# A change to a kernel

A Trainium2 kernel in raw Bass. Each change is traced through the code before it is run; then its result is given, and at the end why.

## The inputs

The reference program's inputs, by name, type and shape:

~~~text
x: float32 [16, 64, 256]
ctx_2048: float32 [16, 64, 256]
mask_BxS2_bk0: bool [16, 64]
L0_attn_Wq: float32 [256, 256]
L0_attn_Wk: float32 [256, 256]
L0_attn_Wv: float32 [256, 256]
L0_attn_Wo: float32 [256, 256]
L0_ffn_w_router: float32 [8, 256]
L0_ffn_wg: float32 [8, 640, 256]
L0_ffn_wu: float32 [8, 640, 256]
L0_ffn_wd: float32 [8, 256, 640]
L0_ffn_sg: float32 [2, 640, 256]
L0_ffn_su: float32 [2, 640, 256]
L0_ffn_sd: float32 [2, 256, 640]
L1_attn_Wq: float32 [256, 256]
L1_attn_Wk: float32 [256, 64]
L1_attn_Wv: float32 [256, 64]
L1_attn_Wo: float32 [256, 256]
L1_attn_lam: float32 [16]
L1_ffn_router_w: float32 [16, 256]
L1_ffn_expert_bias: float32 [16]
L1_ffn_gate_proj: float32 [16, 256, 224]
L1_ffn_up_proj: float32 [16, 256, 224]
L1_ffn_down_proj: float32 [16, 224, 256]
~~~

## The kernel

This version passes the check below. Parts that the changes do not touch are left out, as marked.

~~~python
from contextlib import ExitStack
import numpy as np
import concourse.bass as bass
from concourse import mybir
F32 = mybir.dt.float32
F32R = mybir.dt.float32r
BF16 = mybir.dt.bfloat16
U8 = mybir.dt.uint8
ALU = mybir.AluOpType
ACT = mybir.ActivationFunctionType
AX = mybir.AxisListType.X
P = 128
BATCH, SEQ, D = 16, 64, 256
TOKENS = BATCH * SEQ
TILES = TOKENS // P
# ... lines 16 to 20 left out
KV = 4
JP = 2
# ... lines 23 to 28 left out
E1, I1, TOP1 = 16, 224, 4
# ... lines 30 to 36 left out
MORE1 = (TOKENS * TOP1 - E1) // P
BLOCKS1 = FIXED1 + MORE1
REGION1 = TOKENS // P
SPARE1 = E1 * REGION1
# ... lines 41 to 46 stand in the diff
K_ALL = 621
R_BLK, R_UP, R_ALL = 0, 48, 176
A_QK, A_V, A_O, A_R = 0, 512, 768, 1024
A_ALL = 1032
W_QK, W_V, W_O, W_R = 0, 320, 384, 640
W_ALL = 656
def end_program(nc, semaphores):
    nc.clear_and_free_semaphores(semaphores)
# ... lines 55 to 57 left out
        self.eng, self.sem, self.per_round = eng, sem, per_round
    def start(self, i, n=0):
        self.base, self.n = i * self.per_round, n
    def done(self, ins):
        ins.then_inc(self.sem, 1)
        self.n += 1
    def wait(self):
        self.eng.wait_ge(self.sem, self.base + self.n)
    def end(self):
        assert self.n == self.per_round, (self.n, self.per_round)
def bc(ap, axis, n):
    ap = ap.unsqueeze(axis)
    shape = list(ap.shape)
    shape[axis] = n
    return ap.broadcast_to(shape)
def decoder_kernel(nc, x, consts, routing, w_attn0, ctx_rows, ctx_cols, ctx_lhs, blank_values, mask, w_shared0, w_routed0, w_attn1, lam, bias1, w_ffn1,
                   out, ctx_dram, blank_ctx, rows0_dram, y0_dram, rows1_dram, y1_dram):
    with ExitStack() as whole:
        X = whole.enter_context(nc.sbuf_tensor("X", [P, TILES, D], F32))
        K = whole.enter_context(nc.sbuf_tensor("K", [P, K_ALL], F32))
        KR = whole.enter_context(nc.sbuf_tensor("KR", [P, R_ALL], F32))
        ps = whole.enter_context(nc.psum_tensor("ps", [P, 8, 512], F32))
        dest0 = whole.enter_context(nc.sbuf_tensor("dest0", [P, TOP0, TILES], mybir.dt.int32))
        wk0 = whole.enter_context(nc.sbuf_tensor("wk0", [P, TOP0, TILES], F32))
        with nc.sbuf_tensor("XN", [P, TILES, D], F32) as XN, \
                nc.sbuf_tensor("xh", [P, C, TOKENS], F32R) as xh, \
                nc.sbuf_tensor("xl", [P, C, TOKENS], F32R) as xl, \
                nc.sbuf_tensor("logits0", [P, TILES, E0], F32) as logits0, ExitStack() as early:
            raw0 = [early.enter_context(nc.sbuf_tensor(f"raw0{n}", [P, WC0], F32)) for n in range(W_SLOTS0)]
            w0_loaded = [nc.alloc_semaphore(f"w0_loaded{n}") for n in range(W_SLOTS0)]
            attention0(nc, x, consts, routing, w_attn0, ctx_rows, ctx_cols, mask, X, XN, xh, xl, K, KR, ps, logits0, rows0_dram,
                       rows1_dram, w_shared0, raw0, w0_loaded)
            routed_experts(nc, "f0", w_shared0, w_routed0, rows0_dram, y0_dram, X, XN, xh, xl, K, KR, ps, logits0, dest0, wk0,
                           raw0, w0_loaded, ctx_rows, ctx_dram, blank_ctx)
        eb1 = whole.enter_context(nc.sbuf_tensor("eb1", [P, MORE1], mybir.dt.int32))
        rb1 = whole.enter_context(nc.sbuf_tensor("rb1", [P, MORE1], mybir.dt.int32))
# ... lines 94 to 102 stand in the diff
    semaphores = []
    with ctx:
        def sb(name, shape, dt=F32):
            return ctx.enter_context(nc.sbuf_tensor("a_" + name, shape, dt))
        def slots(name, shape, dt=F32):
            return [sb(f"{name}{s}", shape, dt) for s in range(2)]
        def sem(name):
            semaphores.append(nc.alloc_semaphore("a_" + name))
            return semaphores[-1]
        W = sb("W", [P, C, A_ALL])
        idb = sb("idb", [P, P], BF16)
        causal = sb("causal", [P, SEQ], BF16)
# ... lines 115 to 120 left out
        blank = sb("blank", [P, REGION1, ROW1])
# ... lines 122 to 142 left out
        xs = slots("xs", [P, P])
# ... lines 144 to 147 left out
        x_loaded = [sem(f"x_loaded{h}") for h in range(2)]
        w_loaded = sem("w_loaded")
# ... lines 150 to 197 left out
        block = ctx.enter_context(nc.Block())
        ident = K[:, K_ID:K_ID + P]
# ... lines 200 to 202 left out
        def bank(s, n):
# ... lines 204 to 207 left out
        def _(sp):
            sp.dma_start(K[:], consts).then_inc(k_loaded, 16)
            sp.dma_start(X[:, 0:2], x[:, 0:2]).then_inc(x_loaded[0], 16)
            sp.dma_start(W[:], w_attn).then_inc(w_loaded, 16)
            sp.dma_start(X[:, 2:TILES], x[:, 2:TILES]).then_inc(x_loaded[1], 16)
            sp.dma_start(KR[:], routing).then_inc(mask_loaded, 16)
# ... lines 214 to 221 left out
            sp.dma_start(rows_dram.rearrange("(b p) d -> p b d", p=P), bc(empty[:], 1, BLOCKS0)).then_inc(rows_cleared, 16)
# ... lines 223 to 226 left out
            sp.dma_start(rows1_dram[SPARE1], blank[:, 0]).then_inc(regions_cleared, 16)
# ... lines 228 to 239 left out
        def _(pool):
# ... lines 241 to 243 left out
            nc.gpsimd.memset(blank[:, :, D + E1:ROW1], 2 * FAR).then_inc(blank_set, 1)
# ... lines 245 to 280 left out
        def _(dve):
            step = Steps(dve, dve_step, 0)
            step.start(0)
            def set_masks():
                nc.vector.tensor_copy(idb[:], ident)
                nc.vector.tensor_copy(causal[:], K[:, K_CAUSAL:K_CAUSAL + SEQ]).then_inc(causal_set, 1)
# ... lines 287 to 301 left out
            def take(t):
                if t is None:
                    return
                if t == 0:
                    dve.wait_ge(k_loaded, 16)
                    dve.wait_ge(x_loaded[0], 16)
                if t == 2:
                    dve.wait_ge(x_loaded[1], 16)
# ... lines 310 to 322 left out
            def place_k(t, c):
# ... lines 324 to 328 left out
                nc.vector.tensor_tensor(
                    Kbd[s][:, c].rearrange("p b (h k) -> p b h k", h=CH), bc(kT[:, c], 2, CH),
                    bc(bc(K[:, K_H16:K_H16 + CH], 1, B2), 3, SEQ), ALU.mult).then_inc(k_placed, 1)
# ... lines 332 to 348 left out
            def add_attention(t):
# ... lines 350 to 352 left out
                nc.vector.tensor_tensor(X[:, t, :], bank(t % 2, 0)[:, 0:D], X[:, t, :], ALU.add).then_inc(x_added, 1)
                dve.wait_ge(x_added, t + 1)
                normalise(t, 1)
            def x_shift(t):
# ... lines 357 to 365 left out
                nc.vector.tensor_reduce(xm[s][:, 0:1], xs[s][:], AX, ALU.max, negate=True).then_inc(x_max_ready, 1)
# ... lines 367 to 406 left out
        def _(act):
            def apply_norm(t, k):
# ... lines 409 to 413 left out
                nc.scalar.activation(to, X[:, t, :], ACT.Identity, bias=shift_by[k][s][:], scale=rstd[k][s][:]).then_inc(xn_ready[k], 1)
# ... lines 415 to 434 left out
            def keep_qT(t):
# ... lines 436 to 439 left out
                nc.scalar.copy(qT[s][:], bank(s, 0)[:, 0:D].rearrange("p (c t) -> p c t", c=C)).then_inc(qT_ready, 1)
# ... lines 441 to 446 left out
            def keep_pT(t, h):
# ... lines 448 to 451 left out
                nc.scalar.copy(PT[s][:, 4 * h:4 * h + 4, :], bank(s, h).rearrange("p (h q) -> p h q", h=4)).then_inc(pT_ready[h], 1)
            def keep_aT(t):
# ... lines 454 to 457 left out
                nc.scalar.copy(aT[s][:], bank(s, 2)[:, 0:D].rearrange("p (c t) -> p c t", c=C)).then_inc(aT_ready, 1)
            def x_exps(t):
# ... lines 460 to 463 left out
                nc.scalar.activation(xs[s][:], xs[s][:], ACT.Exp, bias=xm[s][:, 0:1], accum_out=xm[s][:, 1:2]).then_inc(x_exp_ready, 1)
# ... lines 465 to 501 left out
        def _(pe):
# ... lines 503 to 516 left out
            def project(t):
# ... lines 518 to 520 left out
                if t == 0:
                    pe.wait_ge(w_loaded, 16)
# ... lines 523 to 640 left out
    end_program(nc, semaphores)
def routed_experts(nc, tag, w_shared, w_routed, rows_dram, y_dram, X, XN, xh, xl, K, KR, ps, logits, dest, wk, raw, w_loaded,
                   ctx_rows, ctx_dram, blank_ctx):
    ctx = ExitStack()
    semaphores = list(w_loaded)
# ... lines 646 to 652 left out
    R_SLOTS, X_SLOTS = 3, 6
# ... lines 654 to 660 left out
    with ctx:
        def sb(name, shape, dt=F32):
            return ctx.enter_context(nc.sbuf_tensor(f"{tag}_{name}", shape, dt))
        def sem(name):
            semaphores.append(nc.alloc_semaphore(f"{tag}_{name}"))
            return semaphores[-1]
# ... lines 667 to 681 left out
        after = sb("after", [P, BLOCKS0, E0])
# ... lines 683 to 688 left out
        eb = sb("eb", [P, BLOCKS0], mybir.dt.int32)
# ... lines 690 to 699 left out
        xs = [sb(f"xs{n}", [P, D]) for n in range(X_SLOTS)]
# ... lines 701 to 729 left out
        scattered = sem("scattered")
        rg_loaded = [sem(f"rg_loaded{n}") for n in range(R_SLOTS)]
        rd_loaded = [sem(f"rd_loaded{n}") for n in range(R_SLOTS)]
        xs_loaded = [sem(f"xs_loaded{n}") for n in range(X_SLOTS)]
# ... lines 734 to 753 left out
        def _(sp):
            for j in range(W_SLOTS, SHARED_CHUNKS):
                sp.wait_ge(wh_ready, j - W_SLOTS + 1)
                sp.wait_ge(wl_ready, j - W_SLOTS + 1)
                sp.dma_start(raw[j % W_SLOTS][:], w_shared[j]).then_inc(w_loaded[j % W_SLOTS], 16)
# ... lines 759 to 769 left out
            def load_rows(b):
                if b >= X_SLOTS:
                    sp.wait_ge(x_turned, b - X_SLOTS + 1)
                sp.dma_start(xs[b % X_SLOTS][:], rows_dram[b * P:(b + 1) * P]).then_inc(xs_loaded[b % X_SLOTS], 16)
            def store_block(b):
                sp.wait_ge(y_kept, b + 1)
                sp.dma_start(y_dram[b * P:(b + 1) * P], ys[b % 2][:]).then_inc(y_stored[b % 2], 16)
# ... lines 777 to 780 left out
            sp.wait_ge(scattered, 16 * TILES * TOP0)
            for b in range(X_SLOTS):
                load_rows(b)
            for b in range(BLOCKS0):
# ... lines 785 to 790 left out
                if b == CTX_AT:
                    sp.wait_ge(row_set, 1)
                    for n in range(SB):
                        sp.dma_start(blank_ctx[:, n], row_of[:].bitcast(F32)).then_inc(blank_stored, 16)
                if b == CTX_AT + CTX_PARTS:
                    sp.wait_ge(ctx_high, CTX_PARTS)
                    sp.dma_start(ctx_dram[0].rearrange("t p d -> p t d"), chigh[:].bitcast(F32)).then_inc(ctx_stored, 16)
                    sp.wait_ge(ctx_low, CTX_PARTS)
                    sp.dma_start(ctx_dram[1].rearrange("t p d -> p t d"), craw[:]).then_inc(ctx_stored, 16)
# ... lines 800 to 804 left out
        def _(pool):
            nc.gpsimd.memset(ones[:], 1.0).then_inc(ones_set, 1)
            pool.wait_ge(slots_ready, 1)
            for t in range(TILES):
                for k in range(TOP0):
                    pool.indirect_dma_start(rows_dram, bass.IndirectOffsetOnAxis(ap=dest[:, k, t:t + 1], axis=0), XN[:, t, :], None
                                            ).then_inc(scattered, 16)
        @block.scalar
        def _(act):
            def split(j):
                act.wait_ge(w_loaded[j % W_SLOTS], 16 * (j // W_SLOTS + 1))
# ... lines 816 to 844 left out
            for u in range(RU):
                if u % PER == 0 and CTX_AT <= u // PER < CTX_AT + CTX_PARTS:
                    high_ctx(u // PER - CTX_AT)
                if u == PER:
                    act.wait_ge(row_cleared, 1)
                    nc.scalar.copy(row_of[96:100], bc(K[96:100, K_ONE4:K_ONE4 + G4], 2, D)).then_inc(row_set, 1)
# ... lines 851 to 856 left out
        def _(dve):
# ... lines 858 to 867 left out
            tri = K[:, K_TRI0:K_TRI0 + E0 * E0].rearrange("p (e f) -> p e f", f=E0)
# ... lines 869 to 874 left out
            def compare():
                other, own = bc(scores[:], 2, E0), bc(scores[:], 3, E0)
# ... lines 877 to 1006 left out
            for t in range(TILES):
                dve.wait_ge(turned, t + 1)
                nc.vector.tensor_tensor(X[:, t, :], ps[:, t % 4, 0:D], X[:, t, :], ALU.add).then_inc(x_added, 1)
        @block.tensor
        def _(pe):
# ... lines 1012 to 1070 left out
            def turn_x(b):
                pe.wait_ge(xs_loaded[b % X_SLOTS], 16 * (b // X_SLOTS + 1))
                if b >= 1:
                    pe.wait_ge(x_kept, b)
                for c in range(C):
                    mm = nc.tensor.transpose(ps[:, 6, c * P:(c + 1) * P], xs[b % X_SLOTS][:, c * P:(c + 1) * P], ident)
# ... lines 1077 to 1121 left out
                for c in range(C):
                    part = oT[c][t // 4][:, (t % 4) * P:(t % 4 + 1) * P]
                    mm = nc.tensor.transpose(ps[:, t % 4, c * P:(c + 1) * P], part, ident)
                mm.then_inc(turned, 1)
# ... lines 1126 to 1132 stand in the diff
    BLK = 2 * KV
    SC = (HD // 2) ** -0.5
    XSC = 8.0 ** -0.5
    QROWS, KROWS = 96, 96 + G4
# ... lines 1137 to 1140 left out
    FIRST, RETS, OUT = 3, 5, 7
# ... lines 1142 to 1146 left out
    assert sorted(M_TURN + G_TURN) == list(range(TURNS))
    with ctx:
        def sb(name, shape, dt=F32):
            return ctx.enter_context(nc.sbuf_tensor("b_" + name, shape, dt))
        def slots(name, shape, dt=F32):
            return [sb(f"{name}{s}", shape, dt) for s in range(2)]
        def sem(name):
            semaphores.append(nc.alloc_semaphore("b_" + name))
            return semaphores[-1]
        W = sb("W", [P, C, W_ALL])
        idb = sb("idb", [P, P], BF16)
        sel = sb("sel", [P, SB, 2, 3, 32], F32R)
        causal = sb("causal", [P, SEQ], BF16)
# ... lines 1160 to 1167 left out
        above = sb("above", [P, E1, E1])
        equal = sb("equal", [P, E1, E1])
# ... lines 1170 to 1173 left out
        hit = slots("hit", [P, TOP1, E1])
        slot_at = slots("slot_at", [P, E1])
        destf = slots("destf", [P, TOP1])
        dest = slots("dest", [P, TOP1], mybir.dt.int32)
        row = slots("row", [P, ROW1])
# ... lines 1179 to 1186 left out
        big = sb("big", [P, E1, REGION1 - 1])
        square = sb("square", [P, E1, E1])
        after = sb("after", [P, MORE1, E1])
# ... lines 1190 to 1207 left out
        Kbd = slots("Kbd", [P, BLK, SEQ])
        Vbd = slots("Vbd", [P, B2, 2, 2 * HD])
        mx = slots("mx", [P, UNITS * BLK])
# ... lines 1211 to 1246 left out
        read_cross = sem("read_cross")
# ... lines 1248 to 1285 left out
        compared = sem("compared")
        ranked = sem("ranked")
# ... lines 1288 to 1294 left out
        dest_ready = sem("dest_ready")
        scattered = [sem(f"scattered{s}") for s in range(2)]
        block_step = sem("block_step")
        block = ctx.enter_context(nc.Block())
        ident = K[:, K_ID:K_ID + P]
# ... lines 1300 to 1305 left out
        def _(sp):
            sp.dma_start(W[:], w_attn).then_inc(loaded, 16)
            sp.dma_start(biast[:], bc(bias, 0, P)).then_inc(loaded, 16)
            for jj in range(2):
                sp.dma_start(lamt[jj * SEQ:(jj + 1) * SEQ], bc(lam[jj], 0, SEQ)).then_inc(loaded, 16)
            def load_v(t, s):
                sp.dma_start(vraw[s][:], ctx_lhs[t]).then_inc(ctx_loaded[s], 16)
            def place_ctx(t, s):
                for n, part in enumerate((0, 1, 0)):
                    for g in range(G4):
                        rows = slice(32 * n + 8 * g, 32 * n + 8 * g + 8)
                        src = ctx_dram[part, t].rearrange("(b g r) n -> g r b n", b=SB, g=G4)[g]
                        sp.dma_start(Cx[s][rows, :, g, :].bitcast(F32), src).then_inc(ctx_placed[s], 16)
            sp.wait_ge(gathered[0], 16 * TOP0)
            for s in range(2):
                sp.dma_start(Cx[s][:].bitcast(F32), blank_ctx).then_inc(cx_blank[s], 16)
                sp.dma_start(VT[s][:], blank_values).then_inc(vt_blank[s], 16)
# ... lines 1323 to 1329 left out
                    load_v(i * 2 + s, s)
                    sp.wait_ge(ret_ready, i * 2 + s - 1)
                    place_ctx(i * 2 + s, s)
            for n in range(W_SLOTS1):
# ... lines 1334 to 1339 stand in the diff
            step.start(0)
            nc.gpsimd.memset(half[:], -0.5)
            nc.gpsimd.memset(ones[:], 1.0).then_inc(ones_set, 1)
            def gather(t):
                for k in range(TOP0):
                    pool.indirect_dma_start(yg[t][k][:], None, y_dram, bass.IndirectOffsetOnAxis(ap=y_dest[:, k, t:t + 1], axis=0)
# ... lines 1346 to 1380 left out
            def normalise_diff(t, b):
                if t is None:
                    return
                s, u = t % 2, slice(b * JP, (b + 1) * JP)
                pool.wait_ge(relu_ready, t * B2 + b + 1)
                pool.wait_ge(dsum_ready, t * B2 + b + 1)
# ... lines 1387 to 1393 stand in the diff
                step.done(nc.gpsimd.tensor_tensor(equal[:], equal[:], tri, ALU.mult))
                step.wait()
                nc.gpsimd.tensor_tensor(above[:], above[:], equal[:], ALU.add).then_inc(ranked, 1)
            def scatter(t):
# ... lines 1398 to 1400 left out
                pool.wait_ge(dest_ready, t + 1)
                for k in range(TOP1):
                    pool.indirect_dma_start(rows_dram.rearrange("b p d -> (b p) d"),
                                            bass.IndirectOffsetOnAxis(ap=dest[t % 2][:, k:k + 1], axis=0), row[t % 2][:], None
                                            ).then_inc(scattered[t % 2], 16)
# ... lines 1406 to 1433 left out
        def _(dve):
# ... lines 1435 to 1437 left out
            def set_masks():
                nc.vector.tensor_copy(idb[:], ident)
                nc.vector.tensor_copy(causal[:], K[:, K_CAUSAL:K_CAUSAL + SEQ]).then_inc(mask_set, 1)
            def set_selectors():
# ... lines 1442 to 1446 left out
                nc.vector.tensor_copy(upper[:], KR[:, R_UP:R_UP + P])
# ... lines 1448 to 1451 left out
            def add_rows(t):
                dve.wait_ge(gathered[t], 16 * TOP0)
                for k in range(TOP0):
                    ins = nc.vector.scalar_tensor_tensor(out=X[:, t, :], in0=yg[t][k][:], scalar=wk[:, k, t:t + 1], in1=X[:, t, :],
# ... lines 1456 to 1466 left out
            def take(t):
                if t is not None:
                    dve.wait_ge(rows_added, t + 1)
                    normalise(X[:, t, :], t % 2, 0)
            def rope(t):
# ... lines 1472 to 1476 left out
                nc.vector.tensor_tensor(qk[s][:].rearrange("p (h d) -> p h d", d=HD), src.rearrange("p (h d) -> p h d", d=HD),
                                        bc(K[:, K_COS1:K_COS1 + HD], 1, HEADS + KV), ALU.mult)
                q4 = src.rearrange("p (h e d) -> p h e d", e=2, d=HD // 2)
                sin = bc(K[:, K_SIN1:K_SIN1 + HD], 1, HEADS + KV).rearrange("p h (e d) -> p h e d", e=2)
                r4 = rot[s][:].rearrange("p (h e d) -> p h e d", e=2, d=HD // 2)
                nc.vector.tensor_tensor(r4, q4[:, :, ::-1, :], sin, ALU.mult).then_inc(rope_parts, 1)
            def place_k(t):
# ... lines 1484 to 1486 left out
                nc.vector.tensor_tensor(Kbd[t % 2][:], bc(ps[:, 1, 0:SEQ], 1, BLK), bc(K[:, K_B8:K_B8 + BLK], 2, SEQ),
                                        ALU.mult).then_inc(k_placed, 1)
            def shift(t, k):
# ... lines 1490 to 1494 left out
                m = mx[s][:, u * BLK:(u + 1) * BLK]
# ... lines 1496 to 1525 left out
            def add_attention(t):
# ... lines 1527 to 1529 left out
                nc.vector.tensor_tensor(X[:, t, :], ps[:, 1, 0:D], X[:, t, :], ALU.add).then_inc(x_added, 1)
                dve.wait_ge(x_added, t + 1)
                normalise(X[:, t, :], t % 2, 1)
            def query_rows(t):
# ... lines 1534 to 1537 left out
                nc.vector.tensor_scalar(xq[:], X[:, t, :], mv[s][:, 0:1], rstd[s][:], ALU.subtract, ALU.mult).then_inc(xn_ready[1], 1)
# ... lines 1539 to 1544 left out
            def maxima(t, k):
# ... lines 1546 to 1548 left out
                nc.vector.tensor_reduce(smax[t % 2][:, k // C, k % C, :], ps[:, FIRST:FIRST + 2, :].rearrange("p u (g n) -> p (u g) n", g=2),
                                        AX, ALU.max, negate=True).then_inc(s_max, 1)
            def add_cross(t):
# ... lines 1552 to 1556 left out
                nc.vector.tensor_tensor(crossed[:], ps[:, OUT, 0:D], rden[:], ALU.mult).then_inc(read_cross, 1)
                dve.wait_ge(read_cross, t + 1)
                step.done(nc.vector.tensor_tensor(X[:, t, :], crossed[:], X[:, t, :], ALU.add))
                step.wait()
                normalise(X[:, t, :], 2, 2)
            def place(t):
# ... lines 1563 to 1565 left out
                step.done(nc.vector.tensor_tensor(hit[s][:], hit[s][:], bc(slot_at[s][:], 1, TOP1), ALU.mult))
# ... lines 1567 to 1569 left out
                nc.vector.tensor_copy(dest[s][:], destf[s][:]).then_inc(dest_ready, 1)
            def take_slots(t):
                dve.wait_ge(prefixed, t + 1)
                nc.vector.tensor_tensor(slot_at[t % 2][:], ps[:, t % 2, 0:E1], K[:, K_REG:K_REG + E1], ALU.add).then_inc(slots_read, 1)
                place(t)
            def take_logits(t):
# ... lines 1576 to 1580 left out
                if 0 < t < TILES - 1:
                    dve.wait_ge(prefixed, t)
                    nc.vector.tensor_tensor(slot_at[1 - s][:], ps[:, OUT, D:D + E1], K[:, K_REG:K_REG + E1], ALU.add).then_inc(slots_read, 1)
# ... lines 1584 to 1587 left out
            def expert_probs(t):
# ... lines 1589 to 1596 left out
                other, mine = bc(probs[s][:], 1, E1), bc(probs[s][:], 2, E1)
                nc.vector.tensor_tensor(above[:], other, mine, ALU.is_gt)
                nc.vector.tensor_tensor(equal[:], other, mine, ALU.is_equal).then_inc(compared, 1)
            def pick(t):
# ... lines 1601 to 1607 stand in the diff
                step.wait()
                nc.vector.tensor_copy(chosen[:, t * E1:(t + 1) * E1], picked[s][:]).then_inc(chosen_ready, 1)
                step.done(nc.vector.tensor_tensor(kept[s][:], probs[s][:], picked[s][:], ALU.mult))
                step.wait()
                step.done(nc.vector.tensor_reduce(total[s][:], kept[s][:], AX, ALU.add))
                nc.vector.tensor_tensor(hit[s][:], bc(rank[s][:], 1, TOP1), bc(KR[:, R_BLK:R_BLK + TOP1], 2, E1),
# ... lines 1614 to 1616 left out
                nc.vector.tensor_scalar(row[s][:, D + E1:ROW1], rank[s][:], float(TOKENS), K[:, K_TOK + t:K_TOK + t + 1],
# ... lines 1618 to 1620 left out
            def assign_blocks():
                b_steps.start(0)
                dve.wait_ge(counted, 1)
                iota = KR[:, R_BLK:R_BLK + E1]
                nc.vector.tensor_tensor(own[:, 0:FIXED1], bc(iota, 2, FIXED1), bc(iota, 1, FIXED1), ALU.is_equal)
                b_steps.done(nc.vector.tensor_scalar(share[:], ps[:, 2, 0:E1], 1.0 / P, None, ALU.mult))
                b_steps.wait()
                b_steps.done(nc.vector.tensor_tensor(big[:], bc(share[:], 2, REGION1 - 1), bc(KR[:, R_BLK + 1:R_BLK + REGION1], 1, E1), ALU.is_gt))
# ... lines 1629 to 1631 left out
                tri = K[:, K_TRI1:K_TRI1 + E1 * E1].rearrange("p (e f) -> p e f", f=E1)
                nc.vector.tensor_scalar(skip[:], extra[:], -1.0, float(REGION1), ALU.mult, ALU.add)
                b_steps.done(nc.vector.tensor_tensor(square[:], bc(extra[:], 1, E1), tri, ALU.mult))
# ... lines 1635 to 1639 left out
                b_steps.done(nc.vector.tensor_tensor(after[:], bc(upto[:], 1, MORE1), bc(KR[:, R_BLK:R_BLK + MORE1], 2, E1), ALU.is_le))
# ... lines 1641 to 1647 left out
                nc.vector.tensor_copy(eb[:], ebf[:])
                b_steps.done(nc.vector.tensor_tensor(rbf[:], rbf[:], KR[:, R_BLK + 1:R_BLK + 1 + MORE1], ALU.add))
                b_steps.wait()
                nc.vector.tensor_scalar(rb[:], rbf[:], float(SPARE1), None, ALU.min)
                nc.vector.tensor_tensor(own[:, FIXED1:BLOCKS1], bc(ebf[:], 2, E1), bc(iota, 1, MORE1), ALU.is_equal)
# ... lines 1653 to 1704 left out
        def _(act):
            def apply_norm(t, k):
# ... lines 1707 to 1710 left out
                if k == 2 and t >= 2:
                    act.wait_ge(scattered[t % 2], 16 * TOP1 * (t // 2))
                to = row[t % 2][:, 0:D] if k == 2 else xn[t % 2][:]
                nc.scalar.activation(to, X[:, t, :], ACT.Identity, bias=shift_by[n][:], scale=rstd[n][:]).then_inc(xn_ready[k], 1)
            def keep_xT(t, k):
# ... lines 1716 to 1718 left out
                to, bank = (xT[t % 2], int(t == 1)) if k == 0 else (cT, OUT)
                nc.scalar.copy(to[:], ps[:, bank, 0:D].rearrange("p (c t) -> p c t", c=C)).then_inc(xT_ready[k], 1)
# ... lines 1721 to 1736 left out
            def exps(t, b):
# ... lines 1738 to 1740 left out
                eb = e[t % 2][:, b * JP:(b + 1) * JP].rearrange("p u g h k -> p (u g h k)")
                nc.scalar.activation(eb, eb, ACT.Exp, scale=SC).then_inc(exp_ready, 1)
# ... lines 1743 to 1777 left out
            def keep_q(t):
# ... lines 1779 to 1781 left out
                nc.scalar.copy(Q[t % 2][0:QROWS].rearrange("p b m -> p (b m)"),
                               ps[0:QROWS, FIRST:FIRST + 2, :].rearrange("p u n -> p (u n)")).then_inc(q_ready, 1)
            def keep_max(t, b):
# ... lines 1785 to 1787 left out
                nc.scalar.copy(Q[t % 2][QROWS:KROWS, b], ps[QROWS:KROWS, RETS + M_TURN[b] % 2, 0:D]).then_inc(turn_read, 1)
# ... lines 1789 to 1801 left out
            def exp_logits(t):
# ... lines 1803 to 1806 left out
                nc.scalar.activation(lexp[s][:], lg[s][:], ACT.Exp, bias=lmax[s][:], accum_out=lsum[s][:]).then_inc(l_exp, 1)
# ... lines 1808 to 1854 left out
        def _(pe):
            def turn_xn(t, k):
# ... lines 1857 to 1863 left out
                else:
                    pe.wait_ge(read_cross, t + 1)
                of, bank = (xn[t % 2], int(t == 1)) if k == 0 else (row[t % 2], OUT)
# ... lines 1867 to 1910 left out
            def score(t, j):
# ... lines 1912 to 1924 left out
                for b in range(B2):
                    bank = ps[:, (j * B2 + b) % 3, :]
                    nc.tensor.matmul(bank.rearrange("p (h k) -> p h k", k=SEQ), idb[:], bc(causal[:], 1, BLK),
                                     start=True, stop=False)
                for b in range(B2):
                    rows = slice(b * SEQ, (b + 1) * SEQ)
                    bank = ps[:, (j * B2 + b) % 3, :]
# ... lines 1932 to 1966 left out
            def spread_q(t):
# ... lines 1968 to 1975 left out
                for b in range(SB):
                    at = slice(b % 2 * D, (b % 2 + 1) * D)
                    for n in range(2):
                        mm = nc.tensor.matmul(ps[0:QROWS, FIRST + b // 2, at], sel[:, b, n].rearrange("p n r -> p (n r)"),
                                              (xq_hi, xq_lo)[n][:], start=(n == 0), stop=(n == 1))
                mm.then_inc(q_spread, 1)
            def first_scores(t, n):
# ... lines 1983 to 1990 left out
                nc.tensor.matmul(ps[:, FIRST + n % 2, :], Q[s][0:QROWS, b, c * P:(c + 1) * P],
                                 Cx[s][0:QROWS, b, 2 * h:2 * h + 2, :].rearrange("p g n -> p (g n)"),
                                 start=True, stop=True).then_inc(s_ready, 1)
            def turn_max(t, b):
# ... lines 1995 to 1999 left out
                for c in range(C):
                    mm = nc.tensor.matmul(ps[QROWS:KROWS, RETS + M_TURN[b] % 2, c * P:(c + 1) * P], smax[t % 2][:, b, c, :], ident,
                                          start=True, stop=True, tile_position=(0, QROWS))
                mm.then_inc(turn_filled, 1)
            def second_scores(t, g):
# ... lines 2005 to 2010 left out
                for c in range(C):
                    mm = nc.tensor.matmul(ps[:, RETS + G_TURN[g] % 2, c * D:(c + 1) * D], Cx[s][0:KROWS, g // G4, g % G4, c * P:(c + 1) * P],
# ... lines 2013 to 2052 left out
            def route(t):
                if t is None:
                    return
                pe.wait_ge(xT_ready[2], t + 1)
                if 0 < t < TILES - 1:
                    count_in_front(t - 1, ps[:, OUT, D:D + E1])
                for c in range(C):
# ... lines 2060 to 2068 stand in the diff
            pe.wait_ge(loaded, 64)
            pe.wait_ge(rows_added, 1)
            keep_busy(8)
            for n in SPAN:
                e_, a_, b_, c_ = tiles(n)
                if a_ == 0:
                    keep_busy(3)
# ... lines 2076 to 2082 left out
                if a_ in (0, 1):
                    keep_busy(5)
                score(a_, 1)
                if a_ == 0:
# ... lines 2087 to 2090 left out
                    keep_busy(6)
                    pe.wait_ge(diff_ready, 1)
                    keep_busy(8)
                    pe.wait_ge(relu_ready, 1)
                    keep_busy(4)
                second_scores(c_, 9)
                second_scores(c_, 10)
                spread_q(b_)
                if b_ == 0:
                    keep_busy(6)
                weigh_ctx(c_, 1)
# ... lines 2102 to 2112 stand in the diff
                first_scores(b_, 3)
                if b_ == 0:
                    keep_busy(8)
                second_scores(c_, 14)
# ... lines 2117 to 2119 left out
                first_scores(b_, 5)
                turn_max(b_, 0)
                weigh_ctx(c_, 3)
                turn_probs(a_, 0)
# ... lines 2124 to 2130 stand in the diff
                turn_max(b_, 1)
                weigh_values(a_)
                second_scores(b_, 3)
                turn_xn(front(e_), 0)
                project_out(a_)
                first_scores(b_, 8)
                first_scores(b_, 9)
                second_scores(b_, 4)
                project(front(e_))
# ... lines 2140 to 2146 stand in the diff
                turn_qk(front(e_))
                second_scores(b_, 6)
                first_scores(b_, 12)
                first_scores(b_, 13)
            count_in_front(TILES - 1, ps[:, 1, 0:E1])
# ... lines 2152 to 2161 stand in the diff
    with ctx:
        def sb(name, shape, dt=F32):
            return ctx.enter_context(nc.sbuf_tensor(f"{tag}_{name}", shape, dt))
        def sem(name):
            semaphores.append(nc.alloc_semaphore(f"{tag}_{name}"))
# ... lines 2167 to 2173 stand in the diff
        hT = [sb(f"hT{n}", [P, 2, P]) for n in range(2)]
        aux = [sb(f"aux{n}", [P, 2, E1]) for n in range(2)]
        pick = [sb(f"pick{n}", [P, 2]) for n in range(A_SLOTS)]
        to = [sb(f"to{n}", [P, 1], mybir.dt.int32) for n in range(A_SLOTS)]
# ... lines 2178 to 2184 stand in the diff
        x_kept = sem("x_kept")
        scored = sem("scored")
        silu = sem("silu")
        h_ready = sem("h_ready")
# ... lines 2189 to 2202 left out
        block = ctx.enter_context(nc.Block())
        ident = K[:, K_ID:K_ID + P]
# ... lines 2205 to 2207 left out
        def _(sp):
            def load_weights(b):
                if b < FIXED1:
                    expert = b
                else:
                    expert = sp.value_load(eb[0:1, b - FIXED1:b - FIXED1 + 1], min_val=0, max_val=E1 - 1)
                if b >= W_SLOTS:
                    sp.wait_ge(down_done, b - W_SLOTS + 1)
                sp.dma_start(rw[b % W_SLOTS][:], w_dram[expert]).then_inc(w_loaded[b % W_SLOTS], 16)
            def load_rows(b):
                if b < FIXED1:
                    at = b * REGION1
                else:
                    at = sp.value_load(rb[0:1, b - FIXED1:b - FIXED1 + 1], min_val=0, max_val=SPARE1)
                if b >= X_SLOTS:
# ... lines 2223 to 2230 stand in the diff
            for b in range(W_SLOTS, X_SLOTS):
                load_rows(b)
            for b in range(W_SLOTS, BLOCKS1):
                if b + X_SLOTS - W_SLOTS < BLOCKS1:
                    load_rows(b + X_SLOTS - W_SLOTS)
# ... lines 2236 to 2238 left out
            per_tile = y_dram[0:TOP1 * TOKENS].rearrange("(k t p) d -> t p k d", k=TOP1, p=P)
            for t in range(TILES):
                sp.dma_start(yk[t][:], per_tile[t]).then_inc(yk_loaded[t], 16)
            for t in range(TILES):
                sp.wait_ge(x_added, t + 1)
                sp.dma_start(out[:, t, :], X[:, t, :]).then_inc(stored, 16)
            sp.wait_ge(stored, 16 * TILES)
        @block.gpsimd
        def _(pool):
# ... lines 2248 to 2250 left out
            for b in range(BLOCKS1):
                pool.wait_ge(to_ready, b + 1)
                pool.wait_ge(y_kept, b + 1)
                pool.indirect_dma_start(y_dram, bass.IndirectOffsetOnAxis(ap=to[b % A_SLOTS][:, 0:1], axis=0), ys[b % Y_SLOTS][:], None
# ... lines 2255 to 2271 left out
        def _(dve):
# ... lines 2273 to 2277 left out
            def pick_own(b):
                dve.wait_ge(xs_loaded[b % X_SLOTS], 16 * (b // X_SLOTS + 1))
                nc.vector.tensor_tensor(aux[b % 2][:], xs[b % X_SLOTS][:, D:ROW1].rearrange("p (a e) -> p a e", a=2), bc(own[:, b, :], 1, 2),
# ... lines 2281 to 2293 left out
            nc.vector.tensor_scalar(nowhere[:], KR[:, R_BLK:R_BLK + BLOCKS1], float(P), K[:, K_PAD:K_PAD + 1], ALU.mult,
# ... lines 2295 to 2311 left out
            for t in range(TILES):
# ... lines 2313 to 2315 left out
                nc.vector.tensor_tensor(X[:, t, :], X[:, t, :], yk[t][:, 2], ALU.add).then_inc(whole_sum, 1)
                dve.wait_ge(whole_sum, t + 1)
                dve.wait_ge(pair_sum, t + 1)
                nc.vector.tensor_tensor(X[:, t, :], ps[:, t, 0:D], X[:, t, :], ALU.add).then_inc(x_added, 1)
        @block.tensor
        def _(pe):
            def turn_x(b):
                pe.wait_ge(xs_loaded[b % X_SLOTS], 16 * (b // X_SLOTS + 1))
                if b >= 1:
                    pe.wait_ge(x_kept, b)
                for c in range(C):
                    mm = nc.tensor.transpose(ps[:, 6, c * P:(c + 1) * P], xs[b % X_SLOTS][:, c * P:(c + 1) * P], ident)
                mm.then_inc(x_turned, 1)
            def gate_up(b):
                pe.wait_ge(w_loaded[b % W_SLOTS], 16 * (b // W_SLOTS + 1))
# ... lines 2331 to 2333 left out
                for c in range(C):
                    mm = nc.tensor.matmul(ps[:, b % 4, 0:GU], xT[b % 2][:, c, :], rw[b % W_SLOTS][:, c * GU:(c + 1) * GU],
# ... lines 2336 to 2344 left out
            def down(b):
# ... lines 2346 to 2348 left out
                for c, n in enumerate((P, I1 - P)):
                    mm = nc.tensor.matmul(down_bank(b), hT[b % 2][0:n, c, :], rw[b % W_SLOTS][0:n, DN + c * D:DN + (c + 1) * D],
                                          start=(c == 0), stop=(c == 1))
                mm.then_inc(down_done, 1)
# ... lines 2353 to 2358 stand in the diff
                if b + 1 < BLOCKS1:
                    turn_x(b + 1)
                if b >= 1:
                    turn_h(b - 1)
# ... lines 2363 to 2367 left out
            keep_busy(24)
# ... lines 2369 to 2371 left out
            keep_busy(30)
# ... lines 2373 to 2377 left out
    end_program(nc, semaphores)
def tables():
# ... lines 2380 to 2392 left out
    for at, n in ((K_TRI0, E0), (K_TRI1, E1)):
# ... lines 2394 to 2397 left out
    k[:, K_PAD] = TOP1 * TOKENS + p
# ... lines 2399 to 2404 left out
def blank_values():
# ... lines 2406 to 2411 left out
def kernel(x, ctx_2048, mask_BxS2_bk0, L0_attn_Wq, L0_attn_Wk, L0_attn_Wv, L0_attn_Wo, L0_ffn_w_router, L0_ffn_wg,
# ... lines 2413 to 2443 left out
    arrays = {
# ... lines 2445 to 2450 left out
        "ctx_lhs": ctx.reshape(TILES, GT, 8, C, P).transpose(0, 4, 3, 1, 2),
        "blank_values": blank_values(),
# ... lines 2453 to 2456 left out
        "lam": a["L1_attn_lam"].reshape(KV, JP, 2).transpose(2, 1, 0),
        "bias1": a["L1_ffn_expert_bias"],
        "w_ffn1": experts(a["L1_ffn_gate_proj"], a["L1_ffn_up_proj"], a["L1_ffn_down_proj"]),
# ... lines 2460 to 2468 left out
    rows1 = nc.dram_tensor("rows1", (SPARE1 + 1, P, ROW1), F32).ap()
# ... lines 2470 to 2473 left out
~~~

## The check

Each version is built for the chip and then run in the instruction-level simulator with its race detector on. The run must end, and the outputs must be finite and agree with the reference within bounds. A version can fail by a data race, a semaphore race, a deadlock, NaN or inf, wrong values, a read of memory that it has not written, or a refusal by the build. The simulator fills memory that was never written with NaN and refuses most reads of bytes that still belong to an earlier tile. The race detector takes semaphore waits and drains, with what follows from them, as order. Queue order serves between TensorE's matmuls and transposes, except in the row-tile case below; on another engine it does not order a compute instruction's write after an earlier compute instruction's read, whatever the distance. It also counts as data races, when nothing orders them, two engines on one PSUM bank and 32-partition quadrant, reads included; two matmuls from different row tiles of one tiling mode into one bank and quadrant; and two Pool instructions in which different Q7 cores both read or both write the same 16 partitions, the cores being counted from each operand's start partition. A wait on an engine's compute instruction covers its earlier compute instructions. Most reads of SBUF or PSUM bytes last written under another tensor's name are refused, padding included.

## Change 1, to the kernel above

~~~diff
--- before.py
+++ after.py
@@ -41,6 +41,7 @@
 ROW1 = D + 2 * E1
 W1 = C * 2 * I1 + 2 * D
 W_SLOTS1 = 4
+X_FIRST1 = 4
 FAR = 16384.0
 K_ID, K_COS, K_SIN0, K_SIN1, K_H16, K_B8, K_CAUSAL, K_TRI0, K_TRI1, K_ONE4, K_COS1, K_TOK, K_REG, K_PAD = (
     0, 128, 144, 160, 176, 184, 192, 256, 320, 576, 580, 596, 604, 620)
@@ -94,9 +95,11 @@
         own1 = whole.enter_context(nc.sbuf_tensor("own1", [P, BLOCKS1, E1], F32))
         rw1 = [whole.enter_context(nc.sbuf_tensor(f"rw1{n}", [P, W1], F32)) for n in range(W_SLOTS1)]
         w1_loaded = [nc.alloc_semaphore(f"w1_loaded{n}") for n in range(W_SLOTS1)]
+        xs1 = [whole.enter_context(nc.sbuf_tensor(f"xs1{n}", [P, ROW1], F32)) for n in range(X_FIRST1)]
+        x1_loaded = [nc.alloc_semaphore(f"x1_loaded{n}") for n in range(X_FIRST1)]
         attention1(nc, w_attn1, ctx_lhs, blank_ctx, blank_values, lam, bias1, X, K, KR, ps, ctx_dram, y0_dram, dest0, wk0, rows1_dram, w_ffn1, rw1, w1_loaded, eb1, rb1,
-                   own1)
-        sparse_experts(nc, "f1", w_ffn1, rows1_dram, y1_dram, X, K, KR, ps, rw1, w1_loaded, eb1, rb1, own1, out)
+                   own1, xs1, x1_loaded)
+        sparse_experts(nc, "f1", w_ffn1, rows1_dram, y1_dram, X, K, KR, ps, rw1, w1_loaded, eb1, rb1, own1, xs1, x1_loaded, out)
 def attention0(nc, x, consts, routing, w_attn, ctx_rows, ctx_cols, mask, X, XN, xh, xl, K, KR, ps, logits, rows_dram,
                rows1_dram, w_shared, raw, w_shared_loaded):
     ctx = ExitStack()
@@ -1126,7 +1129,8 @@
             for _ in range(10):
                 nc.tensor.matmul(ps[:, 5, :], zeros[:, 0:P], zeros[:], start=True, stop=True)
     end_program(nc, semaphores)
-def attention1(nc, w_attn, ctx_lhs, blank_ctx, blank_values, lam, bias, X, K, KR, ps, ctx_dram, y_dram, y_dest, wk, rows_dram, w_ffn, rw, w_loaded, eb, rb, own):
+def attention1(nc, w_attn, ctx_lhs, blank_ctx, blank_values, lam, bias, X, K, KR, ps, ctx_dram, y_dram, y_dest, wk, rows_dram, w_ffn, rw, w_loaded, eb, rb, own, xs,
+               x_loaded):
     ctx = ExitStack()
     semaphores = []
     UNITS = B2 * JP
@@ -1334,6 +1338,8 @@
                 sp.dma_start(rw[n][:], w_ffn[n]).then_inc(w_loaded[n], 16)
             for s in range(2):
                 sp.wait_ge(scattered[s], 16 * TOP1 * TILES // 2)
+            for b in range(X_FIRST1):
+                sp.dma_start(xs[b][:], rows_dram[b * REGION1]).then_inc(x_loaded[b], 16)
         @block.gpsimd
         def _(pool):
             step = Steps(pool, pool_step, 0)
@@ -1387,7 +1393,7 @@
                 db = d[s][:, u].rearrange("p u g k -> p (u g) k")
                 nc.gpsimd.tensor_tensor(db, db, bc(dsum[s][:, b * JP * KV:(b + 1) * JP * KV], 2, SEQ), ALU.mult).then_inc(probs_ready, 1)
             def rank_experts(t):
-                if t is None:
+                if t is None or t == TILES - 1:
                     return
                 pool.wait_ge(compared, t + 1)
                 tri = K[:, K_TRI1:K_TRI1 + E1 * E1].rearrange("p (e f) -> p e f", f=E1)
@@ -1601,7 +1607,15 @@
                 if t is None:
                     return
                 s = t % 2
-                dve.wait_ge(ranked, t + 1)
+                if t < TILES - 1:
+                    dve.wait_ge(ranked, t + 1)
+                else:
+                    dve.wait_ge(compared, t + 1)
+                    tri = K[:, K_TRI1:K_TRI1 + E1 * E1].rearrange("p (e f) -> p e f", f=E1)
+                    step.done(nc.vector.tensor_tensor(equal[:], equal[:], tri, ALU.mult))
+                    step.wait()
+                    step.done(nc.vector.tensor_tensor(above[:], above[:], equal[:], ALU.add))
+                    step.wait()
                 step.done(nc.vector.tensor_reduce(rank[s][:], above[:], AX, ALU.add))
                 step.wait()
                 step.done(nc.vector.tensor_scalar(picked[s][:], rank[s][:], float(TOP1) - 0.5, None, ALU.is_lt))
@@ -2060,9 +2074,9 @@
                     mm = nc.tensor.matmul(ps[:, OUT, 0:E1], cT[:, c, :], W[:, c, W_R:W_R + E1],
                                           start=(c == 0), stop=(c == C - 1))
                 mm.then_inc(logits_ready, 1)
-            def keep_busy(n):
+            def keep_busy(n, bank=RETS):
                 for _ in range(n):
-                    nc.tensor.matmul(ps[:, RETS, :].rearrange("p (h k) -> p h k", k=SEQ), idb[:], bc(causal[:], 1, BLK),
+                    nc.tensor.matmul(ps[:, bank, :].rearrange("p (h k) -> p h k", k=SEQ), idb[:], bc(causal[:], 1, BLK),
                                      start=True, stop=True)
             pe.wait_ge(mask_set, 1)
             keep_busy(22)
@@ -2102,11 +2116,15 @@
                 if c_ == TILES - 1:
                     count_in_front(TILES - 2, ps[:, 0, 0:E1])
                 turn_max(c_, 3)
+                if c_ == TILES - 1:
+                    keep_busy(4, FIRST)
                 first_scores(b_, 0)
                 first_scores(b_, 1)
                 if b_ == 0:
                     keep_busy(4)
                 second_scores(c_, 11)
+                if c_ == TILES - 1:
+                    keep_busy(3, FIRST)
                 second_scores(c_, 12)
                 second_scores(c_, 13)
                 first_scores(b_, 2)
@@ -2124,7 +2142,13 @@
                 second_scores(b_, 0)
                 first_scores(b_, 6)
                 first_scores(b_, 7)
+                if c_ == TILES - 1:
+                    keep_busy(3, FIRST)
                 spread_ret(c_)
+                if c_ == TILES - 1:
+                    keep_busy(8, FIRST)
+                    pe.wait_ge(read_cross, TILES)
+                    keep_busy(10, FIRST)
                 second_scores(b_, 1)
                 second_scores(b_, 2)
                 turn_probs(a_, 1)
@@ -2140,7 +2164,13 @@
                 turn_xn(c_, 2)
                 first_scores(b_, 10)
                 first_scores(b_, 11)
+                if c_ == TILES - 1:
+                    keep_busy(2, FIRST)
                 route(c_)
+                if c_ == TILES - 1:
+                    keep_busy(8, FIRST)
+                    pe.wait_ge(compared, TILES)
+                    keep_busy(8, FIRST)
                 second_scores(b_, 5)
                 if e_ == 0:
                     keep_busy(3)
@@ -2152,10 +2182,14 @@
             for t in range(TILES):
                 mm = nc.tensor.matmul(ps[:, 2, 0:E1], ones[:], chosen[:, t * E1:(t + 1) * E1], start=(t == 0), stop=(t == TILES - 1))
             mm.then_inc(counted, 1)
+            pe.wait_ge(dest_ready, TILES)
+            keep_busy(30, FIRST)
+            pe.wait_ge(scattered[(TILES - 1) % 2], 16 * TOP1 * TILES // 2)
+            keep_busy(10, FIRST)
     end_program(nc, semaphores)
-def sparse_experts(nc, tag, w_dram, rows_dram, y_dram, X, K, KR, ps, rw, w_loaded, eb, rb, own, out):
+def sparse_experts(nc, tag, w_dram, rows_dram, y_dram, X, K, KR, ps, rw, w_loaded, eb, rb, own, xs_first, x_loaded, out):
     ctx = ExitStack()
-    semaphores = list(w_loaded)
+    semaphores = list(w_loaded) + list(x_loaded)
     W_SLOTS, X_SLOTS, Y_SLOTS, A_SLOTS = 2 * W_SLOTS1, 10, 4, 4
     GU, HID = 2 * I1, 2 * P
     DN = C * GU
@@ -2167,7 +2201,7 @@
             return semaphores[-1]
         rw = rw + [sb(f"rw{n}", [P, W1]) for n in range(W_SLOTS1, W_SLOTS)]
         w_loaded = w_loaded + [sem(f"w_loaded{n}") for n in range(W_SLOTS1, W_SLOTS)]
-        xs = [sb(f"xs{n}", [P, ROW1]) for n in range(X_SLOTS)]
+        xs = xs_first + [sb(f"xs{n}", [P, ROW1]) for n in range(X_FIRST1, X_SLOTS)]
         xT = [sb(f"xT{n}", [P, C, P]) for n in range(2)]
         gate = [sb(f"gate{n}", [P, I1]) for n in range(2)]
         h = [sb(f"h{n}", [P, HID]) for n in range(2)]
@@ -2178,7 +2212,7 @@
         ys = [sb(f"ys{n}", [P, D]) for n in range(Y_SLOTS)]
         nowhere = sb("nowhere", [P, BLOCKS1])
         yk = [sb(f"yk{t}", [P, TOP1, D]) for t in range(TILES)]
-        xs_loaded = [sem(f"xs_loaded{n}") for n in range(X_SLOTS)]
+        xs_loaded = x_loaded + [sem(f"xs_loaded{n}") for n in range(X_FIRST1, X_SLOTS)]
         h_set = sem("h_set")
         nowhere_set = sem("nowhere_set")
         x_turned = sem("x_turned")
@@ -2223,8 +2257,6 @@
                     sp.wait_ge(x_turned, b - X_SLOTS + 1)
                     sp.wait_ge(aux_masked, b - X_SLOTS + 1)
                 sp.dma_start(xs[b % X_SLOTS][:], rows_dram[at]).then_inc(xs_loaded[b % X_SLOTS], 16)
-            for b in range(W_SLOTS1):
-                load_rows(b)
             for b in range(W_SLOTS1, W_SLOTS):
                 load_weights(b)
                 load_rows(b)
@@ -2353,6 +2385,7 @@
             def keep_busy(n):
                 for _ in range(n):
                     nc.tensor.transpose(ps[:, 6, 0:P], ident, ident)
+            keep_busy(8)
             turn_x(0)
             for b in range(BLOCKS1):
                 gate_up(b)
~~~

### Trace

1. The hunks in order.
- Constant `X_FIRST1 = 4`.
- `decoder_kernel`: four `xs1` tensors [128, 288] F32 and four `x1_loaded` semaphores, passed to both later stages.
- `attention1` signature: gains `xs`, `x_loaded`.
- SP of `attention1`: four row loads after the `scattered` waits.
- Pool `rank_experts`: skips t = 7.
- DVE `pick`: does the ranking of t = 7 in `equal` and `above`.
- PE `keep_busy`: takes a bank; calls on bank 3 (`FIRST`) when `c_ == 7`, with waits on `read_cross`, `compared`, `dest_ready`, `scattered[1]`.
- `sparse_experts`: uses the passed slots and semaphores, drops the loads of blocks 0 to 3, adds `keep_busy(8)` on bank 6.

2. Space and names. ROW1 = 256 + 32 = 288, so a slot is 1152 bytes and four are 4608 bytes per partition. They now live through `attention1` as well; in `sparse_experts` the total is unchanged. The allocations of `attention1` are partly left out, so no sum can be formed. The names `xs1{n}` are new. Each load writes all of [P, ROW1], so `turn_x` and `pick_own` read only bytes written under that name.

3. The early loads: can a row be read before it is scattered? SP runs `sp.wait_ge(scattered[s], 16 * TOP1 * TILES // 2)` for both s. With TOP1 = 4 and TILES = 8 this is 256. Each parity has four tiles with four DMAs of 16 each, 256 in all. Thus every scatter has fully landed: the Trainium skill's DMA page says that the full count means all data landed, and here the whole total is awaited, so increments mixed between DMAs cannot meet it early. Padding rows were cleared in an earlier stage, as for the old loads.

4. Addresses. The old code used `at = b * REGION1` for `b < FIXED1`. The new one reads `rows_dram[b * REGION1]`: 0, 8, 16, 24, the same values. Blocks 4 to 7 follow from `range(W_SLOTS1, W_SLOTS)`, and 8 and 9 from `range(W_SLOTS, X_SLOTS)`. Block 10 reuses slot 0 behind `x_turned >= 1` and `aux_masked >= 1`. No block is skipped or doubled, since `X_FIRST1` equals `W_SLOTS1`.

5. Semaphores across the stage end. Is `x1_loaded` cleared while increments are in flight? `attention1` clears its own `semaphores` list, to which only its `sem()` is seen to append; the passed ones are in the list of `sparse_experts`. There `turn_x(0..3)` and `pick_own` wait for 16 on them before that list is cleared. Slot 0 then waits for 32 at block 10, and the second load is issued only after the first was consumed, so one DMA at a time counts on each semaphore.

6. Ranking on DVE for t = 7. `expert_probs(7)` writes `above`, then `equal` with `.then_inc(compared, 1)`. `pick(7)` waits `compared >= 8`, and a wait on an engine's compute instruction covers its earlier compute instructions, so both are complete. Next comes `equal * tri` and a step wait, `above + equal` and a step wait, then the reduce. Each same-engine read after write has its wait. All operands are F32 SBUF starting at partition 0, legal for VectorE, with no quadrant difference.

7. Does Pool still touch `above` or `equal`? Its last use is t = 6, with `ranked` reaching 7. `pick(6)` on DVE waits `ranked >= 7`; it comes before `pick(7)`, and the rewrite by `expert_probs(7)` follows the consumption of tile 6 in the DVE program. The wait now missing, `ranked >= 8`, was met only by the skipped work. Any other waiter on 8 would stand in left-out lines; none is printed.

8. Step counts. Pool's `Steps(pool, pool_step, 0)` with `start(0)` counts cumulatively, so fewer rounds shift later targets equally. DVE's `step` in `attention1` is created in lines left out. It is used by `add_cross` and `pick`, and `done` raises both `n` and the semaphore, so extra steps keep them together. The per-round assertion in `end` would matter only if it were called on this `step`, and no such call is printed.

9. Bank 3 filler: can DVE still be reading it? `maxima` reads `ps[:, FIRST:FIRST + 2, :]`. With C = 2, `turn_max(c_, 3)` multiplies `smax[:, 3, c]`, produced by maxima k = 6 and 7, the last pair of a tile. PE needs their `s_max` completion to read that SBUF; the wait is in left-out lines 1995–1999, but the dependence itself is printed. The first filler, `keep_busy(4, FIRST)`, comes just after, hence after the last read of bank 3 for tile 7. `keep_q` reads banks 3 and 4 before the first scores overwrite them.

10. Could another tile use bank 3 in that iteration? `b_` is the stage ahead of `c_`: the calls give `c_` the late scores of a tile whose early scores were `b_`'s. With `c_ == 7` the tile ahead would be 8, which does not exist, so `first_scores(b_, ...)` and `spread_q(b_)` have nothing to do. The printed uses by other work are banks 0–2, 5–6 (`RETS`) and 7 (`OUT`). `spread_ret` feeds `add_cross`, which reads `OUT`. Filler operands `idb` and `causal` are constant, and these are matmuls on the whole array. TensorE writes follow queue order, and no engine reads bank 3 afterwards.

11. The new PE waits: can they close a cycle?
- `read_cross >= 8` needs `spread_ret(7)`, already issued; `turn_xn(7, 2)` had the same wait shortly later.
- `compared >= 8` needs the logits of `route(7)`, already issued, then ACT and DVE. Prefixes for tile 6 were issued at the top of the iteration by `count_in_front(TILES - 2, ...)`, so DVE's slot work for 6 does not need PE's later instructions. `count_in_front(7)` needs `pick(7)`, which follows `compared`.
- `dest_ready >= 8` needs `count_in_front(7)` and perhaps `counted`; both are issued before the wait.
- `scattered[1] >= 256` needs only Pool's scatter of tile 7, after `dest_ready`.

12. The last filler against DVE: `take_slots(7)` reads bank 1 and `assign_blocks` bank 2, while the filler writes bank 3. The `counted` group accumulates in bank 2, whose written-bits a `start=True` in bank 3 does not clear, by the Trainium skill's PSUM page: the zero region is one bank.

13. `keep_busy(8)` in `sparse_experts` transposes `ident` into bank 6 before `turn_x(0)` writes there. The first `x_kept` read follows `x_turned`, an increment on a later TensorE instruction, so the filler is complete by then. K was loaded long before.

14. Weighing. No fault was found. The riskiest new access is the filler into bank 3 during the last iteration; it is closed by standing behind `turn_max(c_, 3)` and by there being no tile 8. Remaining doubt lies in unseen lines: SBUF space in `attention1`, the DVE step set-up, and `tiles(n)`. The forecast is that the version will pass.

Verdict before the run: it passes the check (chance of passing: 87 in 100).

### Result

The version passed the check.

## Why change 1 passed

A near version failed with a semaphore race:

~~~text
SemaphoreRace: PE (I-9377) waits for semaphore $198 b_scattered1 >= 240, which can be met by Pool (I-5468) (incremented it to 208), Pool (I-5471) (incremented it to 224), Pool (I-5474) (incremented it to 240) and also by Pool (I-5471) (incremented it to 224), Pool (I-5474) (incremented it to 240), Pool (I-5477) (incremented it to 256): on hardware the wait may pass after either.
~~~

From that version to this one:

~~~diff
--- before.py
+++ after.py
@@ -2184,6 +2184,6 @@
             mm.then_inc(counted, 1)
             pe.wait_ge(dest_ready, TILES)
-            keep_busy(22, FIRST)
-            pe.wait_ge(scattered[(TILES - 1) % 2], 16 * (TOP1 * TILES // 2 - 1))
+            keep_busy(30, FIRST)
+            pe.wait_ge(scattered[(TILES - 1) % 2], 16 * TOP1 * TILES // 2)
             keep_busy(10, FIRST)
     end_program(nc, semaphores)
~~~

The count in the new PE wait could most easily have broken. `scattered[1]` receives 16 from each of 16 DMAs: tiles 1, 3, 5 and 7, `TOP1` = 4 each, 256 in all. Before tile 7's row is written, `act.wait_ge(scattered[t % 2], 16 * TOP1 * (t // 2))` requires 192, so tiles 1, 3 and 5 are already counted and only tile 7's four DMAs remain open.

The near version waited for 16 × 15 = 240. Any three of those four reach it from 192. The message names two such sets: I-5468, I-5471, I-5474, and I-5471, I-5474, I-5477. This version waits for `16 * TOP1 * TILES // 2` = 256, which only all four together reach. Changing `keep_busy(22, FIRST)` to 30 adds filler and does not touch the count.

The rule comes from the message. The Trainium skill's DMA page gives the ground: the engines finish independently, and an intermediate value does not tell which bytes have landed. SP's waits before the early row loads also use 256 for each parity. The near PE wait guarded only filler into bank 3, so no printed consumer would have read wrong data from it (not run).

The other new orders also hold: `pick` waits on `compared` and its own steps, and bank 3 filler follows `turn_max(c_, 3)`.

On a chip. No chip run of this version is shown, and a pass in the simulator leaves that open.

The trace in hindsight. The forecast was right. Step 3 decided it, by the full total of 256, though it applied the rule only to SP; step 11 treated the PE wait solely as a deadlock question.

Step 10, "no engine reads bank 3 afterwards": `sparse_experts` reads `ps[:, t, 0:D]` at t = 3, after new matmul writes.
Step 11, "needs only Pool's scatter of tile 7": 256 counts tiles 1, 3, 5 and 7, 64 each. Also "at the top of the iteration": `count_in_front(TILES - 2, ...)` comes after `weigh_ctx(c_, 1)`, still before `route(c_)`.

Steps 8, 9 and 10 rested on left-out lines (step set-up, `turn_max` waits, `tiles(n)`). The pass settles for the simulator the doubts over space, step counts and tile 8.

To carry over. When a change adds a wait on a semaphore fed by several DMAs in flight, check that the value needs every one of them whose increment is ordered neither after the wait nor after the increments that the wait counts; a count one DMA short of the total can be met by different sets.
